# A change to a kernel

A Trainium2 kernel in raw Bass. Each change is traced through the code before it is run; then its result is given, and at the end why.

## The inputs

The reference program's inputs, by name, type and shape:

~~~text
x: float32 [64, 128, 512]
cond_512: float32 [64, 256]
L0_cond_k_aff_w: float32 [512, 256]
L0_cond_k_aff_b: float32 [512]
L0_cond_k_w: float32 [512, 512]
L0_cond_k_b: float32 [512]
L0_cond_o_aff_w: float32 [512, 256]
L0_cond_o_aff_b: float32 [512]
L0_cond_o_w: float32 [512, 512]
L0_cond_o_b: float32 [512]
L1_cond_W_dec: float32 [256, 15390]
L1_cond_b_dec: float32 [15390]
L1_cond_V: float32 [30, 512]
~~~

## The kernel

This version passes the check below. Parts that the changes do not touch are left out, as marked.

~~~python
import concourse.bass as bass
from concourse import mybir
from contextlib import ExitStack
def cond_resid_kernel(
    nc: bass.Bass,
    x: bass.AP,
    cond: bass.AP,
    k_aff_w: bass.AP,
    k_aff_b: bass.AP,
    k_w: bass.AP,
    k_b: bass.AP,
    o_aff_w: bass.AP,
# ... lines 13 to 19 left out
):
# ... lines 21 to 25 left out
    B, N, F = x.shape
    S = cond.shape[1]
    K = V.shape[0]
    H = 16
    D = F // H
    P = 128
    Q = 4
    T = B // Q
    KT = F // P
    ST = S // P
    TOK = Q * N
    GG = N // 8
# ... lines 38 to 41 left out
    KP = 32
    SCALE = float(D) ** -0.5
    EPS = 1e-8
    SK, DK, SO, DO = range(4)
    NPAR = 4 * KT * Q
    ctx = ExitStack()
    with ctx:
        def sb(name, shape, dt=f32):
            return ctx.enter_context(nc.sbuf_tensor(name, shape, dt))
        def sem(name):
            return ctx.enter_context(nc.semaphore(name))
# ... lines 53 to 60 left out
        pr = cut(2048)
        vt = cut(2048)
# ... lines 63 to 65 left out
        an = cut(2048)
        kq = pr
        yb = turned
        aq = kn
# ... lines 70 to 75 left out
        v_v = vt.rearrange("p (g q d) -> p g q d", g=GG, q=Q)
        aq_v = aq.rearrange("p (h c n) -> p h c n", h=H, n=2)
        an_v = an.rearrange("p (q m n) -> p m q n", m=KT, q=Q)
        yb_v = yb.rearrange("p (q f) -> p q f", q=Q)
        xtok_v = xtok.rearrange("p (q f) -> p q f", q=Q)
        xtb_v = xtb.rearrange("p (s m q n) -> p s m q n", s=3, m=KT, q=Q)
        hi = sb("hi", [P, KT, TOK], f32r)
        lo = sb("lo", [P, KT, TOK], f32r)
# ... lines 84 to 89 left out
        par = sb("par", [P, T, NPAR])
        ubias = sb("ubias", [P, T])
        ust = sb("ust", [P, KT, Q, KP])
        z_hi = sb("z_hi", [P, N], f32r)
        z_lo = sb("z_lo", [P, N], f32r)
# ... lines 95 to 97 left out
        ident = sb("ident", [P, P])
        own = sb("own", [P, 2])
        aff_b = sb("aff_b", [P, 2, KT])
        bias = sb("bias", [P, 2, KT])
        bdec = sb("bdec", [P, KT, K])
        wlast = sb("wlast", [P, ST, KP])
# ... lines 104 to 109 left out
        sty2 = ust[:, :, :, :].rearrange("p (w f) q k -> p w (f q k)", w=2).rearrange("p w (f b) -> p w f b", b=B)
# ... lines 111 to 114 left out
        w_sq = [a.rearrange("p (t o) -> p t o", t=KT) for a in (turned, vt)]
# ... lines 116 to 122 left out
        us = [a.rearrange("p (t q k) -> p t q k", t=T, q=Q)
              for a in (turned, kq, turned, kq)]
        u_dram = nc.dram_tensor("u_scratch", [T, P, KT, Q, KP], f32)
        Gp = ctx.enter_context(nc.psum_tensor("Gp", [P, 4, TOK], f32))
        Wp = ctx.enter_context(nc.psum_tensor("Wp", [P, 4, TOK], f32))
        def g_bank(j):
            return Gp[:, j, :]
        def w_bank(j):
            return Wp[:, j, :]
        ld_cond, ld_aff, ld_small, ld_bias, ld_v = (
            sem(n) for n in ("ld_cond", "ld_aff", "ld_small", "ld_bias", "ld_v"))
        ld_w = [sem("ld_wk"), sem("ld_wo")]
        ld_wc = [sem(f"ld_wc{n}") for n in range(NC)]
        st_u = [sem(f"st_u{n}") for n in range(4)]
        cleared_ident, made_ident, made_own, padded = (
            sem(n) for n in ("cleared_ident", "made_ident", "made_own", "padded"))
        zeroed = sem("zeroed")
        pe_ct, act_ct = sem("pe_ct"), sem("act_ct")
        pe_aff, act_aff = sem("pe_aff"), sem("act_aff")
        pe_sty, dve_sty, act_sty = sem("pe_sty"), sem("dve_sty"), sem("act_sty")
        pe_w, act_whi, act_wsq, dve_wlo = sem("pe_w"), sem("act_whi"), sem("act_wsq"), sem("dve_wlo")
        pe_dem, dve_dem = sem("pe_dem"), sem("dve_dem")
        dve_sum, act_root, dve_newton = sem("dve_sum"), sem("act_root"), sem("dve_newton")
        dve_zlo = sem("dve_zlo")
        act_vhi, dve_vlo = sem("act_vhi"), sem("dve_vlo")
        pe_ul, act_ul = sem("pe_ul"), sem("act_ul")
        pe_u, act_u, pe_ut, dve_u, dve_pad = (
            sem(n) for n in ("pe_u", "act_u", "pe_ut", "dve_u", "dve_pad"))
        x_in = sem("x_in")
        u_in = sem("u_in")
        k0_moved, k0_placed, cleared_p = sem("k0_moved"), sem("k0_placed"), sem("cleared_p")
        k_moved, k_moved_pool = sem("k_moved"), sem("k_moved_pool")
        k_placed, k_placed_pool = sem("k_placed"), sem("k_placed_pool")
        a_moved, a_moved_pool = sem("a_moved"), sem("a_moved_pool")
        stored = [sem(f"stored{b}") for b in range(Q)]
        pe_t, pe_q, pe_s, pe_v, pe_pv, pe_o, pe_z, pe_y, pe_x = (
# ... lines 159 to 164 stand in the diff
            sem(n) for n in ("dve_sub", "dve_rsum", "dve_inv", "dve_prob", "dve_turned"))
        dve_lo, dve_max, dve_bp, dve_alo, dve_x1, dve_kp, dve_y = (
            sem(n) for n in ("dve_lo", "dve_max", "dve_bp", "dve_alo", "dve_x1", "dve_kp", "dve_y"))
        def steps(eng, body):
            for t in range(T + 1):
                body(t, t % 3, t < T - 1, t < T, t >= 1)
        def later(t):
            return t >= 2
        def place(n):
            return n % NC
        def chunks_there(n):
            return sum(place(k) == place(n) for k in range(n + 1))
        def chunk_before(n):
            return max((k for k in range(n) if place(k) == place(n)), default=None)
# ... lines 179 to 190 stand in the diff
        @block.sync
        def _(sp):
            sp.dma_start(cond_sb, cond[:, :]).then_inc(ld_cond, 16)
            for w, a in enumerate((k_aff_w, o_aff_w)):
                sp.dma_start(aff_in[:, w], a.rearrange("(t p) s -> p t s", p=P)).then_inc(ld_aff, 16)
            for w, a in enumerate((k_aff_b, o_aff_b)):
                sp.dma_start(aff_b[:, w, :], a.rearrange("(t p) -> p t", p=P),
                             allow_slow_non_contiguous=True).then_inc(ld_small, 16)
            sp.dma_start(w_in[0], k_w.rearrange("(t p) i -> p t i", p=P)).then_inc(ld_w[0], 16)
            sp.dma_start(xtok_v, x[0:Q].rearrange("q n f -> n q f")).then_inc(x_in, 16)
            for w, a in enumerate((k_b, o_b)):
                sp.dma_start(bias[:, w, :], a.rearrange("(t p) -> p t", p=P),
# ... lines 203 to 230 left out
            def body(t, r, nxt, cur, prev):
                if prev and t < T - 2:
                    load_x(t + 2)
                if nxt and prev:
                    sp.wait_ge(act_k, 4 * (t + 2))
                    for n in range(KS):
# ... lines 237 to 239 left out
                        sp.dma_start(group(kq, q, k), group(kn, k, q)).then_inc(k_moved, 16)
                if nxt:
                    sp.wait_ge(pe_s, 4 * (t + 1))
                    sp.wait_ge(dve_kp, t + 2)
                    for q in range(2):
                        p = slice(32 * q, 32 * (q + 1))
                        sp.dma_start(bds[p, q, :], kp[p, :, :, :].rearrange("p g c e -> p (g c e)"))\
                          .then_inc(k_placed, 16)
# ... lines 248 to 254 stand in the diff
                    if prev:
                        sp.wait_ge(act_ahi, 4 * t)
                        sp.wait_ge(dve_alo, 4 * t)
                    for n in range(AS):
                        k, q = n // Q, n % Q
                        sp.dma_start(group(an, k, q), group(aq, q, k)).then_inc(a_moved, 16)
                if cur:
                    if prev:
# ... lines 263 to 266 left out
                    sp.dma_start(ust[:, :, :, :], u_dram[t]).then_inc(u_in, 16)
                if prev:
                    for b in range(Q):
                        y_there(sp, t - 1, b)
                        sp.dma_start(out[Q * (t - 1) + b], yb_v[:, b, :]).then_inc(stored[b], 16)
            steps(sp, body)
            for b in range(Q):
                sp.wait_ge(stored[b], 16 * T)
        @block.gpsimd
        def _(pool):
            pool.memset(ident[:, :], 0.0).then_inc(cleared_ident, 1)
            pool.wait_ge(cleared_ident, 1)
            pool.affine_select(out=ident[:, :], in_=ident[:, :], compare_op=ALU.not_equal, fill=1.0, base=0,
# ... lines 280 to 287 left out
            for q in range(Q):
                pool.dma_start(blast[KP * q:KP * q + K, :], b_dec[F * K:(F + 1) * K].rearrange("(k a) -> k a", a=1))\
                    .then_inc(ld_v, 16)
                pool.dma_start(v_rep[KP * q:KP * q + K, :], V[:, :]).then_inc(ld_v, 16)
            pool.memset(k_diag[:, 0:4096], 0.0).then_inc(zeroed, 1)
            pool.wait_ge(act_k, 4)
            for n in range(16):
                k, q = n // Q, n % Q
                pool.dma_start(group(kq, q, k), group(kn, k, q)).then_inc(k0_moved, 16)
# ... lines 297 to 300 left out
            for q in range(Q):
                p = slice(32 * q, 32 * (q + 1))
                pool.dma_start(bds[p, q, :], kp[p, :, :, :].rearrange("p g c e -> p (g c e)")).then_inc(k0_placed, 16)
            def body(t, r, nxt, cur, prev):
                if nxt:
                    pool.wait_ge(act_k, 4 * (t + 2))
                    pool.wait_ge(dve_turned, 2 * t + 1)
                    for n in range(KS if prev else 0, 16):
# ... lines 309 to 311 left out
                        pool.dma_start(group(kq, q, k), group(kn, k, q)).then_inc(k_moved_pool, 16)
                if not prev:
                    pool.memset(p_diag[:, NC * 4 * CC:8192], 0.0).then_inc(cleared_p, 1)
                    for n in range(2 * CH - NC, 2 * CH):
                        pool.wait_ge(pe_u, n + 1)
                        pool.memset(p_diag[:, 4 * CC * place(n):4 * CC * (place(n) + 1)], 0.0).then_inc(cleared_p, 1)
                if nxt:
                    pool.wait_ge(pe_s, 4 * (t + 1))
                    pool.wait_ge(dve_kp, t + 2)
                    for q in range(2, Q):
# ... lines 322 to 328 stand in the diff
                    if prev:
                        pool.wait_ge(act_ahi, 4 * t)
                        pool.wait_ge(dve_alo, 4 * t)
                    for n in range(AS, 16):
# ... lines 333 to 338 stand in the diff
            pe.wait_ge(ld_cond, 16)
            for s in range(ST):
                last = pe.transpose(w_bank(0)[:, s * B:(s + 1) * B], cond_sb[:, s * P:(s + 1) * P], ident[0:B, 0:B])
            last.then_inc(pe_ct, 1)
            pe.wait_ge(ld_aff, 32)
            for w in range(2):
                for s in range(ST):
                    for f in range(KT):
                        last = pe.transpose(g_bank(2 * w + s)[:, f * P:(f + 1) * P],
                                            aff_in[:, w, f, s * P:(s + 1) * P], ident[:, :])
                    last.then_inc(pe_aff, 1)
            pe.wait_ge(act_ct, 1)
            for w in range(2):
                pe.wait_ge(act_aff, 2 * w + 2)
                for f in range(KT):
                    for s in range(ST):
                        last = pe.matmul(w_bank(w)[:, f * B:(f + 1) * B], aff_t[:, w, s, f * P:(f + 1) * P],
# ... lines 356 to 366 left out
            def transpose_u(pair, groups):
                pe.wait_ge(act_u, CH * (pair + 1))
                for n in groups:
                    bank = (g_bank, w_bank)[pair](n % 4)
                    if n >= 4:
                        pe.wait_ge(dve_u, 2 * (8 * pair + n - 3))
                    for k in range(4 * n, min(4 * n + 4, K)):
                        last = pe.transpose(bank[:, (k % 4) * P:(k % 4 + 1) * P],
                                            u_raw.rearrange("p (i k) -> p i k", k=K)[:, :, k], ident[:, :])
                    last.then_inc(pe_ut, 1)
            def demodulation(w, o):
# ... lines 378 to 380 left out
                for i in range(KT):
                    last = pe.matmul(w_bank(w)[:, o * B:(o + 1) * B], w_sq[w][:, i, o * P:(o + 1) * P],
# ... lines 383 to 385 left out
            def project(w, tiles, bank, done, bank_free, part_ready, part_used=None):
                for i in range(KT):
                    part_ready(i)
                    for m in tiles:
                        if i == 0:
                            bank_free(m)
                        for n, (a, b) in enumerate(((w_hi, hi), (w_hi, lo), (w_lo, hi))):
# ... lines 393 to 398 left out
            def turn_weights(w, i):
                for o in range(KT):
                    last = pe.transpose(g_bank(i)[:, o * P:(o + 1) * P], w_in[w][:, o, i * P:(i + 1) * P],
                                        ident[:, :])
# ... lines 403 to 407 left out
            for i in range(KT):
                pe.wait_ge(dve_wlo, i + 1)
                for q in range(Q):
                    last = pe.transpose(g_bank(i)[:, q * N:(q + 1) * N], xtok_v[:, q, i * P:(i + 1) * P], ident[:, :])
# ... lines 412 to 414 left out
            for m in range(KT):
# ... lines 416 to 421 left out
                project(0, (m,), g_bank, pe_q, bank_free, part_ready, pe_hilo if m == 3 else None)
# ... lines 423 to 437 left out
            for q in range(Q):
                for s in range(ST):
                    last = pe.matmul(w_bank(0)[KP * q:KP * (q + 1), 0:T], wlast[:, s, :],
# ... lines 441 to 445 left out
            def body(t, r, nxt, cur, prev):
                def turn_x(n, tiles):
                    pe.wait_ge(x_in, 16 * (n + 1))
                    for i in tiles:
                        if n == 1:
                            pe.wait_ge(act_ul, 1)
                        elif n == 2:
                            pe.wait_ge(dve_u, 32)
                        elif i < 3:
                            pe.wait_ge(dve_x1, 4 * (t - 1) + i + 1)
                        for q in range(Q):
                            last = pe.transpose(w_bank(i)[:, q * N:(q + 1) * N], xtok_v[:, q, i * P:(i + 1) * P],
                                                ident[:, :])
# ... lines 459 to 461 left out
                if cur:
# ... lines 463 to 468 left out
                    for j in range(4):
                        if later(t):
                            y_there(pe, t - 2, j)
                        elif prev:
                            pe.wait_ge(act_aq, 4 * (t - 1) + j + 1)
                        else:
                            pe.wait_ge(dve_u, 16)
                        for g in range(4 * j, 4 * j + 4):
                            for c in range(4):
                                last = pe.matmul(g_bank(j)[32 * c:32 * (c + 1), (g % 4) * P:(g % 4 + 1) * P],
                                                 kp[:, g, c, :], bd_scores[:, :, g, c, :],
                                                 start=True, stop=True)
                        last.then_inc(pe_s, 1)
                    for j in range(4):
# ... lines 483 to 492 stand in the diff
                    def part_ready(i):
                        if 0 in tiles:
                            pe.wait_ge(act_hi, 4 * (t + 1) + i + 1)
                            pe.wait_ge(dve_lo, 4 * (t + 1) + i + 1)
                    project(0, tiles, w_bank, pe_q, bank_free, part_ready, pe_hilo if 3 in tiles else None)
                if nxt:
                    k_projection(0)
                    if not prev:
                        pe.wait_ge(dve_sub, 4)
                        u_chunk(CH)
                        u_chunk(CH + 1)
                    k_projection(1)
                    if not prev:
                        u_chunk(CH + 2)
                        u_chunk(CH + 3)
                    k_projection(2, 3)
                if prev:
                    def bank_free(m):
                        if nxt:
                            pe.wait_ge(act_k, 4 * (t + 1) + m + 1)
# ... lines 513 to 523 stand in the diff
                        if i == 0:
                            bank_free(m)
                        for n, (a, b) in enumerate(((w_hi, hi), (w_hi, lo), (w_lo, hi))):
                            last = pe.matmul(w_bank(m), a[1][:, i, m * P:(m + 1) * P], b[:, i, :],
                                             start=(i == 0 and n == 0), stop=(i == KT - 1 and n == 2))
                        if i == KT - 1:
                            last.then_inc(pe_o, 1)
                    for i in range(3):
                        o_part(0, i)
# ... lines 533 to 544 left out
                if cur:
                    pe.wait_ge(act_v, 4 * (t + 1))
                    for j in range(4):
                        if j % 2 == 0:
                            pe.wait_ge(dve_bp, 2 * t + j // 2 + 1)
                            pe.wait_ge(act_bp, 2 * t + j // 2 + 1)
                        for g in range(4 * j, 4 * j + 4):
                            for q in range(Q):
                                last = pe.matmul(g_bank(j)[32 * q:32 * (q + 1), (g % 4) * P:(g % 4 + 1) * P],
                                                 v_v[:, g, q, :], bd_probs[:, :, g, q, :], start=True, stop=True)
                        last.then_inc(pe_pv, 1)
                if not prev:
                    transpose_u(1, range(4, 8))
# ... lines 558 to 588 stand in the diff
                            last = pe.matmul(g_bank(b), zs[p, :], vs[p, :], start=False, stop=(n == 2),
# ... lines 590 to 595 stand in the diff
        @block.scalar
        def _(act):
            act.wait_ge(pe_ct, 1)
            act.activation(ct[:, :, :].rearrange("p s b -> p (s b)"), w_bank(0)[:, 0:ST * B], ACT.Copy)\
                .then_inc(act_ct, 1)
            for n in range(4):
                act.wait_ge(pe_aff, n + 1)
                act.activation(aff_t[:, n // 2, n % 2, :], g_bank(n), ACT.Copy).then_inc(act_aff, 1)
            act.wait_ge(ld_small, 32)
            for w in range(2):
                act.wait_ge(pe_sty, w + 1)
                for f in range(KT):
                    last = act.activation(sty2[:, w, f, :], w_bank(w)[:, f * B:(f + 1) * B], ACT.Square,
                                          bias=aff_b[:, w, f:f + 1])
                last.then_inc(act_sty, 1)
            def raw_u(n):
# ... lines 612 to 615 left out
                act.activation(u_raw[:, ch * CC:(ch + 1) * CC], u_bank(n)[:, 0:CC], ACT.Copy)\
                    .then_inc(act_u, 1)
            def weight_parts(w, i):
                act.wait_ge(pe_w, 4 * w + i + 1)
                act.activation(w_hi[w][:, i, :], g_bank(i), ACT.Copy).then_inc(act_whi, 1)
                act.activation(w_sq[w][:, i, :], g_bank(i), ACT.Square).then_inc(act_wsq, 1)
# ... lines 622 to 624 left out
            def first_k_out(m):
                act.wait_ge(pe_q, m + 1)
                for q in range(Q):
                    n = (DK * KT + m) * Q + q
                    last = act.activation(kn_v[:, m, q, :], g_bank(m)[:, q * N:(q + 1) * N], ACT.Identity,
                                          bias=bias[:, 0, m:m + 1], scale=par[:, 0, n:n + 1])
# ... lines 631 to 635 left out
            for i in range(KT):
                act.wait_ge(pe_t, i + 1)
                for q in range(Q):
                    n = i * Q + q
                    last = act.activation(hi[:, i, q * N:(q + 1) * N], g_bank(i)[:, q * N:(q + 1) * N],
                                          ACT.Copy, scale=par[:, 0, n:n + 1])
                last.then_inc(act_hi, 1)
                act.activation(xtb_v[:, 0, i].rearrange("p q n -> p (q n)"), g_bank(i), ACT.Identity,
                               bias=bias[:, 1, i:i + 1]).then_inc(act_xtb, 1)
# ... lines 645 to 663 left out
            act.activation(ubias[:, :], w_bank(0)[:, 0:T], ACT.Identity, bias=blast[:, :]).then_inc(act_ul, 1)
            act.activation(v_hi[:, :], v_rep, ACT.Copy).then_inc(act_vhi, 1)
# ... lines 666 to 668 left out
            def factor(t, kind, i, q):
                n = (kind * KT + i) * Q + q
                return par[:, t, n:n + 1]
            def body(t, r, nxt, cur, prev):
                def result_moved():
                    act.wait_ge(a_moved, 16 * AS * t)
                    act.wait_ge(a_moved_pool, 16 * (16 - AS) * t)
                def styled_hi(n, i):
                    act.wait_ge(pe_t, 4 * n + i + 1)
                    for q in range(Q):
                        last = act.activation(hi[:, i, q * N:(q + 1) * N], w_bank(i)[:, q * N:(q + 1) * N],
                                              ACT.Copy, scale=factor(n, SK, i, q))
                    last.then_inc(act_hi, 1)
                def x_with_bias(n, i):
                    act.wait_ge(dve_lo, 4 * n + i + 1)
                    act.activation(xtb_v[:, n % 3, i].rearrange("p q n -> p (q n)"), w_bank(i), ACT.Identity,
                                   bias=bias[:, 1, i:i + 1]).then_inc(act_xtb, 1)
                if not prev:
                    act.wait_ge(pe_q, 4)
                    for i in range(KT):
# ... lines 689 to 716 stand in the diff
                    elif i < KT - 1:
                        act.wait_ge(pe_hilo, 3 * (t + 1) + i + 1)
                    else:
                        act.wait_ge(pe_q, 4 * (t + 2))
                    for q in range(Q):
                        last = act.activation(hi[:, i, q * N:(q + 1) * N], an_v[:, i, q, :], ACT.Copy,
                                              scale=factor(t - 1, SO, i, q))
                    last.then_inc(act_ahi, 1)
                if nxt:
                    if prev:
                        result_moved()
                    else:
                        act.wait_ge(k0_moved, 256)
                    k_out(0)
                    if not prev:
                        raw_u(CH)
                        raw_u(CH + 1)
                    k_out(1)
# ... lines 735 to 741 stand in the diff
                    k_out(2)
# ... lines 743 to 748 stand in the diff
                if cur:
                    if not prev:
                        act.wait_ge(cleared_p, NC + 1)
                    for h in range(2):
                        act.wait_ge(dve_turned, 2 * t + h + 1)
                        c = slice(1024 * h, 1024 * (h + 1))
                        for q in range(DQ, Q):
                            p = slice(32 * q, 32 * (q + 1))
                            last = act.activation(bdp[p, q, c], turned[p, c], ACT.Copy)
                        last.then_inc(act_bp, 1)
                    if nxt:
# ... lines 760 to 767 stand in the diff
                                       g_bank(j).rearrange("p (c h n) -> p h c n", c=16, h=H), ACT.Copy)\
                            .then_inc(act_aq, 1)
                ahead = t + 2 < T
                if ahead:
                    act.wait_ge(pe_q, 4 * (t + 2))
                    if prev:
                        act.wait_ge(pe_o, 4 * t)
                    styled_hi(t + 2, 0)
                if prev:
# ... lines 777 to 798 stand in the diff
                    x_with_bias(t + 2, 0)
                    styled_hi(t + 2, 3)
                    for i in range(1, KT):
                        x_with_bias(t + 2, i)
            steps(act, body)
        @block.vector
        def _(dve):
            dve.wait_ge(made_ident, 1)
            dve.tensor_reduce(own[:, :], ident[:, :].rearrange("p (a n) -> p n a", n=2), axis=AX.X, op=ALU.add)\
                .then_inc(made_own, 1)
            dve.wait_ge(made_own, 1)
            pv = par[:, :, :].rearrange("p t (k f q) -> p k f t q", k=4, f=KT)
            dve.wait_ge(ld_small, 32)
            for w in range(2):
                dve.wait_ge(act_sty, w + 1)
                for f in range(KT):
                    last = dve.tensor_scalar(pv[:, (SK, SO)[w], f],
                                             w_bank(w)[:, f * B:(f + 1) * B].rearrange("p (t q) -> p t q", q=Q),
                                             aff_b[:, w, f:f + 1], None, ALU.add)
                last.then_inc(dve_sty, 1)
            def weight_lo(w):
                for i in range(KT):
                    dve.wait_ge(act_wsq, 4 * w + i + 1)
                    dve.tensor_tensor(w_lo[w][:, i, :], g_bank(i), w_hi[w][:, i, :].bitcast(f32), ALU.subtract)\
                        .then_inc(dve_wlo, 1)
            def add_eps(w):
                dve.wait_ge(pe_dem, w + 1)
                dve.tensor_scalar(dem[:, w, :], w_bank(w)[:, 0:KT * B], EPS, None, ALU.add).then_inc(dve_sum, 1)
            def demodulate(w):
# ... lines 828 to 830 left out
                dve.tensor_tensor(root[:, w, :], inv[:, w, :], inv[:, w, :], ALU.mult).then_inc(dve_newton, 1)
                dve.wait_ge(dve_newton, 4 * w + 2)
                dve.tensor_tensor(root[:, w, :], root[:, w, :], dem[:, w, :], ALU.mult).then_inc(dve_newton, 1)
                dve.wait_ge(dve_newton, 4 * w + 3)
                dve.tensor_scalar(root[:, w, :], root[:, w, :], -0.5, 1.5, ALU.mult, ALU.add).then_inc(dve_newton, 1)
                dve.wait_ge(dve_newton, 4 * w + 4)
                for f in range(KT):
                    c = slice(f * B, (f + 1) * B)
                    last = dve.tensor_tensor(pv[:, (DK, DO)[w], f],
                                             inv[:, w, c].rearrange("p (t q) -> p t q", q=Q),
                                             root[:, w, c].rearrange("p (t q) -> p t q", q=Q), ALU.mult)
                last.then_inc(dve_dem, 1)
            def u_with_bias(pair):
                for n in range(8):
                    ks = min(4, K - 4 * n)
                    dve.wait_ge(pe_ut, 8 * pair + n + 1)
                    bank = (g_bank, w_bank)[pair](n % 4)
# ... lines 848 to 852 left out
            def pad_u(pair):
                for h in range(2):
                    dve.memset(us[2 * pair + h][:, :, :, K:KP], 0.0).then_inc(dve_pad, 1)
            weight_lo(0)
            for i in range(KT):
                dve.wait_ge(act_xtb, i + 1)
                for q in range(Q):
                    c = slice(q * N, (q + 1) * N)
                    n = i * Q + q
                    last = dve.scalar_tensor_tensor(out=lo[:, i, c], in0=g_bank(i)[:, c], scalar=par[:, 0, n:n + 1],
                                                    in1=hi[:, i, c].bitcast(f32), op0=ALU.mult, op1=ALU.subtract)
# ... lines 864 to 877 left out
            dve.tensor_tensor(v_lo[:, :], v_rep, v_hi[:, :].bitcast(f32), ALU.subtract).then_inc(dve_vlo, 1)
            dve.wait_ge(dve_dem, 2)
            dve.wait_ge(act_ul, 1)
            def factor(t, kind, i, q):
                n = (kind * KT + i) * Q + q
                return par[:, t, n:n + 1]
# ... lines 884 to 887 left out
            def body(t, r, nxt, cur, prev):
                def styled_lo(n, i):
                    dve.wait_ge(act_hi, 4 * n + i + 1)
                    for q in range(Q):
                        c = slice(q * N, (q + 1) * N)
                        last = dve.scalar_tensor_tensor(out=lo[:, i, c], in0=w_bank(i)[:, c],
                                                        scalar=factor(n, SK, i, q),
                                                        in1=hi[:, i, c].bitcast(f32),
                                                        op0=ALU.mult, op1=ALU.subtract)
                    last.then_inc(dve_lo, 1)
                def row_maxima(j):
                    dve.wait_ge(pe_s, 4 * t + j + 1)
                    dve.tensor_reduce(rmax[:, 16 * j:16 * (j + 1)],
                                      g_bank(j).rearrange("p (a h n) -> p a n h", h=H, n=2), axis=AX.X, op=ALU.max)\
                        .then_inc(dve_max, 1)
                def attended_lo(i):
                    dve.wait_ge(act_ahi, 4 * (t - 1) + i + 1)
                    for q in range(Q):
                        c = slice(q * N, (q + 1) * N)
                        last = dve.scalar_tensor_tensor(out=lo[:, i, c], in0=an_v[:, i, q, :],
                                                        scalar=factor(t - 1, SO, i, q),
                                                        in1=hi[:, i, c].bitcast(f32),
                                                        op0=ALU.mult, op1=ALU.subtract)
                    last.then_inc(dve_alo, 1)
# ... lines 912 to 914 left out
                if cur:
# ... lines 916 to 921 left out
                    elif not later(t):
                        dve.wait_ge(st_u[3], 16)
                    dve.wait_ge(dve_kp, t + 1)
                    for j in range(4):
                        dve.wait_ge(dve_max, 4 * t + j + 1)
                        c = slice(512 * j, 512 * (j + 1))
                        dve.tensor_tensor(by_token(pr[:, c]), by_token(g_bank(j)), along_heads(rmax[:, 16 * j:16 * (j + 1)]),
                                          ALU.subtract).then_inc(dve_sub, 1)
                    for h in range(2):
                        dve.wait_ge(act_exp, 2 * t + h + 1)
# ... lines 932 to 948 stand in the diff
                        dve.tensor_tensor(by_token(pr[:, c]), by_token(pr[:, c]), along_heads(rown[:, 32 * h:32 * (h + 1)]),
                                          ALU.mult).then_inc(dve_prob, 1)
                        if prev and nxt and h == 0:
                            attended_lo(0)
                def copy_kp():
                    if prev:
                        dve.wait_ge(k_moved, 16 * KS * t)
                    dve.wait_ge(k_moved_pool, 16 * (16 - KS) * t + 256)
                    dve.wait_ge(pe_v, 4 * (t + 1))
                    if prev:
                        dve.wait_ge(k_placed, 32 * t)
                        dve.wait_ge(k_placed_pool, 32 * t)
                    dve.tensor_copy(kp[:, :, :, :].rearrange("p g c (h n) -> p h (g c) n", n=2), kq_v).then_inc(dve_kp, 1)
                def turn(h):
# ... lines 963 to 971 stand in the diff
                            dve.wait_ge(stored[b], 16 * (t - 1))
                    elif not prev:
                        dve.wait_ge(st_u[0], 16)
                    else:
                        dve.wait_ge(st_u[2], 16)
                    turn(0)
                    turn(1)
                if prev and nxt:
                    attended_lo(3)
# ... lines 981 to 983 left out
                if cur:
                    for h in range(2):
                        dve.wait_ge(dve_turned, 2 * t + h + 1)
                        c = slice(1024 * h, 1024 * (h + 1))
                        for q in range(DQ):
                            p = slice(32 * q, 32 * (q + 1))
                            last = dve.tensor_copy(bdp[p, q, c], turned[p, c])
                        last.then_inc(dve_bp, 1)
                if not prev:
                    dve.wait_ge(act_bp, 2)
                    dve.wait_ge(dve_bp, 2)
# ... lines 995 to 997 left out
                def first_layer(m):
                    dve.wait_ge(pe_o, 4 * (t - 1) + m + 1)
                    for q in range(Q):
                        x1 = xtb_v[:, (r + 2) % 3, m, q, :]
                        last = dve.scalar_tensor_tensor(out=x1, in0=w_bank(m)[:, q * N:(q + 1) * N],
                                                        scalar=factor(t - 1, DO, m, q), in1=x1,
                                                        op0=ALU.mult, op1=ALU.add)
                    last.then_inc(dve_x1, 1)
                if prev:
                    for m in range(3):
                        first_layer(m)
                if nxt and prev:
                    copy_kp()
                if prev:
                    first_layer(3)
# ... lines 1013 to 1038 stand in the diff
_INS = ['x', 'cond_512', 'L0_cond_k_aff_w', 'L0_cond_k_aff_b', 'L0_cond_k_w', 'L0_cond_k_b', 'L0_cond_o_aff_w',
        'L0_cond_o_aff_b', 'L0_cond_o_w', 'L0_cond_o_b', 'L1_cond_W_dec', 'L1_cond_b_dec', 'L1_cond_V']
def kernel(**inputs):
    import numpy as _np
    import concourse.bacc as _bacc
    from concourse import mybir as _mybir
    from concourse.bass_utils import run_bass_kernel_spmd as _run
    nc = _bacc.Bacc("TRN2", target_bir_lowering=False, num_devices=1)
# ... lines 1047 to 1056 left out
~~~

## The check

Each version is built for the chip and then run in the instruction-level simulator with its race detector on. The run must end, and the outputs must be finite and agree with the reference within bounds. A version can fail by a data race, a semaphore race, a deadlock, NaN or inf, wrong values, a read of memory that it has not written, or a refusal by the build. The simulator fills memory that was never written with NaN and refuses most reads of bytes that still belong to an earlier tile.

## Change 1, to the kernel above

~~~diff
--- before.py
+++ after.py
@@ -159,6 +159,7 @@
             sem(n) for n in ("pe_t", "pe_q", "pe_s", "pe_v", "pe_pv", "pe_o", "pe_z", "pe_y", "pe_x"))
         pe_hilo = sem("pe_hilo")
         pe_an, act_an, dve_an = sem("pe_an"), sem("act_an"), sem("dve_an")
+        pool_scaled, pool_alo = sem("pool_scaled"), sem("pool_alo")
         act_hi, act_xtb, act_k, act_v, act_exp, act_aq, act_ahi, act_z, act_y, act_bp = (
             sem(n) for n in ("act_hi", "act_xtb", "act_k", "act_v", "act_exp", "act_aq", "act_ahi", "act_z", "act_y", "act_bp"))
         dve_sub, dve_rsum, dve_inv, dve_prob, dve_turned = (
@@ -179,12 +180,17 @@
         def u_bank(n):
             return w_bank(2 + n % 2) if n < CH else g_bank(n % 2)
         def y_by_act(t):
-            return 2 if t == T - 1 else 1
+            return 2 if t >= T - 2 else 1
         def y_there(eng, t, b):
             if b < y_by_act(t):
-                eng.wait_ge(act_y, t + 1 + b)
+                eng.wait_ge(act_y, max(t, 2 * t - T + 2) + 1 + b)
             else:
-                eng.wait_ge(dve_y, 3 * t + b + 1 - y_by_act(t))
+                eng.wait_ge(dve_y, min(3 * t, 2 * t + T - 2) + b + 1 - y_by_act(t))
+        def lo_there(eng, t, i):
+            if t == T - 2:
+                eng.wait_ge(pool_alo, i + 1)
+            else:
+                eng.wait_ge(dve_alo, 4 * (t if t < T - 1 else T - 2) + i + 1)
         def group(a, part, col):
             return a[D * part:D * (part + 1), TOK * col:TOK * (col + 1)]
         block = ctx.enter_context(nc.Block())
@@ -248,7 +254,7 @@
                 if not prev:
                     store_u(3)
                     store_u(2)
-                if nxt:
+                if t < T - 2:
                     sp.wait_ge(act_aq, 4 * (t + 1))
                     if not prev:
                         sp.wait_ge(pe_ut, 16)
@@ -322,7 +328,7 @@
                         p = slice(32 * q, 32 * (q + 1))
                         pool.dma_start(bds[p, q, :], kp[p, :, :, :].rearrange("p g c e -> p (g c e)"))\
                             .then_inc(k_placed_pool, 16)
-                if nxt:
+                if t < T - 2:
                     pool.wait_ge(act_aq, 4 * (t + 1))
                     if not prev:
                         pool.wait_ge(pe_ut, 16)
@@ -333,6 +339,17 @@
                         k, q = n // Q, n % Q
                         pool.dma_start(group(an, k, q), group(aq, q, k)).then_inc(a_moved_pool, 16)
             steps(pool, body)
+            t = T - 2
+            for i in range(KT):
+                pool.wait_ge(act_ahi, 4 * t + i + 1)
+                for q in range(Q):
+                    n = (SO * KT + i) * Q + q
+                    last = pool.tensor_scalar(an_v[:, i, q, :], an_v[:, i, q, :], par[:, t, n:n + 1], None, ALU.mult)
+                last.then_inc(pool_scaled, 1)
+                pool.wait_ge(pool_scaled, i + 1)
+                pool.tensor_tensor(lo[:, i, :].rearrange("p (q n) -> p q n", q=Q), an_v[:, i, :, :],
+                                   hi[:, i, :].bitcast(f32).rearrange("p (q n) -> p q n", q=Q), ALU.subtract)\
+                    .then_inc(pool_alo, 1)
         @block.tensor
         def _(pe):
             pe.wait_ge(made_ident, 1)
@@ -483,10 +500,20 @@
                         if nxt:
                             pe.wait_ge(act_xtb, 4 * (t + 1) + j + 1)
                             pe.wait_ge(dve_lo, 4 * (t + 1) + j + 1)
+                        else:
+                            pe.wait_ge(act_an, j + 1)
                         for g in range(4 * j, 4 * j + 4):
                             last = pe.transpose(w_bank(j)[:, (g % 4) * P:(g % 4 + 1) * P],
                                                 kp[:, g, :, :].rearrange("p c e -> p (c e)"), ident[:, :])
                         last.then_inc(pe_v, 1)
+                def regroup(n):
+                    pe.wait_ge(act_aq, 4 * (n + 1))
+                    for q in range(Q):
+                        p = slice(D * q, D * (q + 1))
+                        for k in range(4):
+                            last = pe.matmul(w_bank(q)[D * k:D * (k + 1), :], ident[p, p], group(aq, q, k),
+                                             start=True, stop=True)
+                        last.then_inc(pe_an, 1)
                 def k_projection(*tiles):
                     def bank_free(m):
                         pe.wait_ge(act_v, 4 * t + m + 1)
@@ -513,11 +540,11 @@
                         elif cur:
                             pe.wait_ge(act_v, 4 * t + m + 1)
                         else:
-                            pe.wait_ge(act_an, 2)
+                            pe.wait_ge(act_an, 4 + 2)
                             pe.wait_ge(dve_an, 2)
                     def part_ready(i):
                         pe.wait_ge(act_ahi, 4 * (t - 1) + i + 1)
-                        pe.wait_ge(dve_alo, 4 * (t - 1) + i + 1)
+                        lo_there(pe, t - 1, i)
                     def o_part(m, i):
                         if m == 0:
                             part_ready(i)
@@ -558,31 +585,37 @@
                 if t + 2 < T:
                     turn_x(t + 2, range(3))
                 if prev:
-                    pe.wait_ge(dve_x1, 4 * t)
+                    z_bank = w_bank(3) if nxt else g_bank(3)
                     pe.wait_ge(u_in, 16 * t)
+                    if nxt:
+                        pe.wait_ge(dve_x1, 4 * t)
+                    elif cur:
+                        pe.wait_ge(act_aq, 4 * (t + 1))
+                    else:
+                        y_there(pe, t - 2, 3)
                     for i in range(KT):
+                        if not nxt:
+                            pe.wait_ge(dve_x1, 4 * (t - 1) + i + 1)
                         for q in range(Q):
-                            last = pe.matmul(w_bank(3)[KP * q:KP * (q + 1), 0:N], ust[:, i, q, :],
+                            last = pe.matmul(z_bank[KP * q:KP * (q + 1), 0:N], ust[:, i, q, :],
                                              xtb_v[:, (r + 2) % 3, i, q, :], start=(i == 0), stop=(i == KT - 1))
                     last.then_inc(pe_z, 1)
+                    if cur and not nxt:
+                        regroup(t)
                     for b in range(Q):
                         if cur:
                             pe.wait_ge(act_aq, 4 * t + b + 1)
                         else:
                             y_there(pe, t - 2, b)
+                        if not nxt and b == 3:
+                            pe.wait_ge(act_z, t)
+                            pe.wait_ge(dve_zlo, t)
                         for i in range(KT):
                             last = pe.matmul(g_bank(b)[:, i * P:(i + 1) * P], xtb_v[:, (r + 2) % 3, i, b, :], ident[:, :],
                                              is_transpose=True, start=(i == 0), stop=False, skip_group_check=True)
                         last.then_inc(pe_x, 1)
                     pe.wait_ge(act_z, t)
                     pe.wait_ge(dve_zlo, t)
-                    if cur and not nxt:
-                        for q in range(Q):
-                            p = slice(D * q, D * (q + 1))
-                            for k in range(4):
-                                last = pe.matmul(w_bank(q)[D * k:D * (k + 1), :], ident[p, p], group(aq, q, k),
-                                                 start=True, stop=True)
-                            last.then_inc(pe_an, 1)
                     for n, (zs, vs) in enumerate(((z_hi, v_hi), (z_hi, v_lo), (z_lo, v_hi))):
                         for b in range(Q):
                             p = slice(KP * b, KP * (b + 1))
@@ -590,6 +623,8 @@
                                              skip_group_check=True)
                             if n == 2:
                                 last.then_inc(pe_y, 1)
+                    if t == T - 2:
+                        regroup(t)
                 if t + 2 < T:
                     turn_x(t + 2, (3,))
             steps(pe, body)
@@ -689,28 +724,32 @@
                         styled_hi(1, i)
                     for i in range(KT):
                         x_with_bias(1, i)
-                if cur:
-                    if prev:
-                        act.wait_ge(pe_pv, 4 * t)
+                def v_out(j):
+                    act.wait_ge(pe_v, 4 * t + j + 1)
+                    act.activation(vt[:, 512 * j:512 * (j + 1)], w_bank(j), ACT.Copy).then_inc(act_v, 1)
+                def exponential(h):
+                    act.wait_ge(dve_sub, 4 * t + 2 * h + 2)
+                    c = slice(1024 * h, 1024 * (h + 1))
+                    act.activation(pr[:, c], pr[:, c], ACT.Exp, scale=SCALE).then_inc(act_exp, 1)
+                if cur and prev:
+                    act.wait_ge(pe_pv, 4 * t)
+                if nxt:
                     for j in range(4):
-                        act.wait_ge(pe_v, 4 * t + j + 1)
-                        act.activation(vt[:, 512 * j:512 * (j + 1)], w_bank(j), ACT.Copy).then_inc(act_v, 1)
+                        v_out(j)
                 def k_out(m):
                     act.wait_ge(pe_q, 4 * (t + 1) + m + 1)
                     for q in range(Q):
                         last = act.activation(kn_v[:, m, q, :], w_bank(m)[:, q * N:(q + 1) * N], ACT.Identity,
                                               bias=bias[:, 0, m:m + 1], scale=factor(t + 1, DK, m, q))
                     last.then_inc(act_k, 1)
-                if cur:
-                    for h in range(2):
-                        act.wait_ge(dve_sub, 4 * t + 2 * h + 2)
-                        c = slice(1024 * h, 1024 * (h + 1))
-                        act.activation(pr[:, c], pr[:, c], ACT.Exp, scale=SCALE).then_inc(act_exp, 1)
+                if nxt:
+                    exponential(0)
+                    exponential(1)
                 def attended_hi(i):
                     if i == 0 and cur and not nxt:
-                        result_moved()
+                        act.wait_ge(act_an, 4)
                     if i == 0 and not cur:
-                        act.wait_ge(act_an, 2)
+                        act.wait_ge(act_an, 4 + 2)
                         act.wait_ge(dve_an, 2)
                     if not nxt:
                         act.wait_ge(pe_o, 4 * (t - 1))
@@ -735,7 +774,25 @@
                     if not prev:
                         raw_u(CH + 2)
                         raw_u(CH + 3)
-                if prev:
+                def y_out(n):
+                    if n == t - 1 and cur:
+                        act.wait_ge(dve_bp, 2 * (t + 1))
+                    for b in range(y_by_act(n)):
+                        act.wait_ge(pe_y, 4 * n + b + 1)
+                        if n >= 1:
+                            act.wait_ge(stored[b], 16 * n)
+                        act.activation(yb_v[:, b, :], g_bank(b), ACT.Copy).then_inc(act_y, 1)
+                if cur and not nxt:
+                    attended_hi(0)
+                    attended_hi(1)
+                    v_out(0)
+                    v_out(1)
+                    exponential(0)
+                    v_out(2)
+                    v_out(3)
+                    exponential(1)
+                    attended_hi(2)
+                elif prev:
                     for i in range(3):
                         attended_hi(i)
                 if nxt:
@@ -743,6 +800,8 @@
                     k_out(3)
                 if prev:
                     attended_hi(3)
+                if not cur:
+                    y_out(t - 2)
                 if not prev:
                     for n in range(CH + 4, 2 * CH):
                         raw_u(n)
@@ -760,8 +819,8 @@
                         if prev:
                             act.wait_ge(k_moved, 16 * KS * t)
                         act.wait_ge(k_moved_pool, 16 * (16 - KS) * t + 256)
-                    elif prev:
-                        result_moved()
+                    else:
+                        act.wait_ge(pe_an, 4)
                     for j in range(4):
                         act.wait_ge(pe_pv, 4 * t + j + 1)
                         act.activation(aq_v[:, :, 16 * j:16 * (j + 1), :],
@@ -777,22 +836,17 @@
                     act.wait_ge(pe_z, t)
                     if later(t):
                         act.wait_ge(pe_y, 4 * (t - 1))
-                    act.activation(z_hi[:, :], w_bank(3)[:, 0:N], ACT.Identity, bias=ubias[:, t - 1:t]).then_inc(act_z, 1)
+                    z_bank = w_bank(3) if nxt else g_bank(3)
+                    act.activation(z_hi[:, :], z_bank[:, 0:N], ACT.Identity, bias=ubias[:, t - 1:t]).then_inc(act_z, 1)
                 if ahead:
                     styled_hi(t + 2, 1)
                     styled_hi(t + 2, 2)
-                if cur and not nxt:
-                    for q in range(2):
-                        act.wait_ge(pe_an, q + 1)
+                if prev and (nxt or not cur):
+                    y_out(t - 1)
+                if cur and not ahead:
+                    for q in range(Q if nxt else 2):
+                        act.wait_ge(pe_an, 4 * (t - T + 2) + q + 1)
                         act.activation(an[:, TOK * q:TOK * (q + 1)], w_bank(q), ACT.Copy).then_inc(act_an, 1)
-                if prev:
-                    if cur:
-                        act.wait_ge(dve_bp, 2 * (t + 1))
-                    for b in range(y_by_act(t - 1)):
-                        act.wait_ge(pe_y, 4 * (t - 1) + b + 1)
-                        if later(t):
-                            act.wait_ge(stored[b], 16 * (t - 1))
-                        act.activation(yb_v[:, b, :], g_bank(b), ACT.Copy).then_inc(act_y, 1)
                 if ahead:
                     if prev:
                         act.wait_ge(pe_x, 4 * t)
@@ -932,17 +986,11 @@
                         dve.tensor_reduce(rsum[:, 32 * h:32 * (h + 1)],
                                           pr[:, 1024 * h:1024 * (h + 1)].rearrange("p (a h n) -> p a n h", h=H, n=2),
                                           axis=AX.X, op=ALU.add).then_inc(dve_rsum, 1)
-                    if not nxt:
-                        attended_lo(0)
-                        attended_lo(1)
                     dve.wait_ge(dve_rsum, 2 * t + 2)
                     dve.reciprocal(rinv[:, :, :], rsum[:, :, :]).then_inc(dve_inv, 1)
                     dve.wait_ge(dve_inv, 2 * t + 1)
                     dve.tensor_tensor(rown[:, :, :], rinv[:, :, :],
                                       own[:, :].unsqueeze(1).to_broadcast([P, GG * Q, 2]), ALU.mult).then_inc(dve_inv, 1)
-                    if not nxt:
-                        attended_lo(2)
-                        attended_lo(3)
                     dve.wait_ge(dve_inv, 2 * t + 2)
                     for h in range(2):
                         c = slice(1024 * h, 1024 * (h + 1))
@@ -963,9 +1011,19 @@
                     dve.wait_ge(dve_prob, 2 * t + h + 1)
                     c = slice(1024 * h, 1024 * (h + 1))
                     dve.transpose(turned[:, c], pr[:, c]).then_inc(dve_turned, 1)
+                def y_out(n):
+                    if n == t - 1 and cur:
+                        dve.wait_ge(act_bp, 2 * (t + 1))
+                    for b in range(y_by_act(n), Q):
+                        dve.wait_ge(pe_y, 4 * n + b + 1)
+                        if n >= 1:
+                            dve.wait_ge(stored[b], 16 * n)
+                        dve.tensor_copy(yb_v[:, b, :], g_bank(b)).then_inc(dve_y, 1)
                 if prev:
                     for i in range(KT) if not cur else (1, 2) if nxt else ():
                         attended_lo(i)
+                if not cur:
+                    y_out(t - 2)
                 if cur:
                     if later(t):
                         for b in range(Q):
@@ -1013,26 +1071,21 @@
                 ahead = t + 2 < T
                 if ahead:
                     styled_lo(t + 2, 0)
+                if cur and not nxt:
+                    for q in range(2, Q):
+                        dve.wait_ge(pe_an, 4 + q + 1)
+                        dve.tensor_copy(an[:, TOK * q:TOK * (q + 1)], w_bank(q)).then_inc(dve_an, 1)
                 if prev:
                     dve.wait_ge(act_z, t)
-                    dve.scalar_tensor_tensor(out=z_lo[:, :], in0=w_bank(3)[:, 0:N], scalar=ubias[:, t - 1:t],
+                    z_bank = w_bank(3) if nxt else g_bank(3)
+                    dve.scalar_tensor_tensor(out=z_lo[:, :], in0=z_bank[:, 0:N], scalar=ubias[:, t - 1:t],
                                              in1=z_hi[:, :].bitcast(f32), op0=ALU.add, op1=ALU.subtract)\
                         .then_inc(dve_zlo, 1)
                 if ahead:
                     styled_lo(t + 2, 1)
                     styled_lo(t + 2, 2)
-                if cur and not nxt:
-                    for q in range(2, Q):
-                        dve.wait_ge(pe_an, q + 1)
-                        dve.tensor_copy(an[:, TOK * q:TOK * (q + 1)], w_bank(q)).then_inc(dve_an, 1)
-                if prev:
-                    if cur:
-                        dve.wait_ge(act_bp, 2 * (t + 1))
-                    for b in range(y_by_act(t - 1), Q):
-                        dve.wait_ge(pe_y, 4 * (t - 1) + b + 1)
-                        if later(t):
-                            dve.wait_ge(stored[b], 16 * (t - 1))
-                        dve.tensor_copy(yb_v[:, b, :], g_bank(b)).then_inc(dve_y, 1)
+                if prev and (nxt or not cur):
+                    y_out(t - 1)
                 if ahead:
                     styled_lo(t + 2, 3)
             steps(dve, body)
~~~

### Trace

1. Hunks in order.
   - New semaphores `pool_scaled`, `pool_alo`.
   - `y_by_act` is 2 for T-2 and T-1; the counts in `y_there` change; `lo_there` is new.
   - SP and Pool drop the `aq`→`an` moves of trip T-2.
   - A Pool tail scales `an` in place and writes `lo`.
   - PE: V transposes of T-1 wait on `act_an`. `regroup` fills W banks in T-2 and T-1. The z product uses `g_bank(3)` in T-1 and T.
   - ACT: `v_out`, `exponential` and `y_out` become functions, trip T-1 is reordered, and there are four `an` copies in T-2 and two in T-1.
   - DVE: no `attended_lo` in T-1, y of T-2 moves to trip T, and the `an` copies come before z_lo.

2. Y counts. ACT gives one increment per step for 0..T-3, then two and two. Before T-3 there are T-3, and `max(T-3, T-4)` = T-3. Before T-2 there are T-2, and both arms give T-2. Before T-1 there are T, and `2t-T+2` = T. For DVE, before T-2: 3T-6 from both arms; before T-1: 3T-6+2 = 3T-4, from `2t+T-2`. All of them agree.

3. Are the dropped moves still waited for? `result_moved` remains under `if nxt: if prev`, so its last use is t = T-2, which needs T-2 batches; moves run in trips 0..T-3, exactly T-2 of them. In T-1 the old uses became `act.wait_ge(act_an, 4)` and `act.wait_ge(pe_an, 4)`. The first `pe_ut` wait sits in trip 0, which still moves for the loop lengths that the code's later trips imply.

4. `regroup(T-2)` in W banks 0..3. Who last read them? The o-projection result is read by `first_layer`; PE waited `dve_x1, 4 * t`. z in `w_bank(3)` is read by ACT and DVE; PE waited `act_z`, `dve_zlo` before the y products. No `turn_x` runs in T-2. Its input needs `act_aq, 4 * (n + 1)` = 4(T-1), present. ACT then waits `pe_an` 1..4 and writes all of `an`. Old readers of `an` are `attended_hi` (ACT itself) and DVE `attended_lo` of data T-3, for which PE waited `dve_alo` 4(T-3)+i+1 before this regroup. The DMA writes of T-3 were waited for by `result_moved`. The copies are ordered.

5. `aq` at T-1 is overwritten after `pe_an >= 4`, so the T-2 regroup has finished reading it. The V transposes into `w_bank(j)` wait `act_an, j + 1`, the copy that read that bank.

6. The Pool tail. It waits `act_ahi` 4(T-2)+i+1, which comes from trip T-1. ACT had read `an_v[:, i]` by then, so in-place scaling does not disturb `hi`. Is `lo` free? ACT waited `pe_o, 4 * (t - 1)` = 4(T-2) before that increment, and the o-projection of trip T-2 follows the K projection in PE order, so all `lo` readers are done. The Trainium skill says a Pool instruction reading another core's output needs a wait; here partitions coincide, and `pool_scaled, i + 1` is waited for besides. Operands are all SBUF, two tensor inputs plus a [P,1] scalar: legal for this engine, no PSUM. The values are (an·scale) − hi, the same two fp32 operations as the DVE form.

7. Can `an` be overwritten in T-1 under the Pool? PE `part_ready` calls `lo_there(pe, T-2, i)`, that is `pool_alo, i + 1`, up to 4. `regroup(T-1)` follows, and ACT and DVE copies wait `pe_an` 5..8. Thus Pool reads precede them. `hi` and `lo` in trip T are written after `pe_o` 4(T-1), again behind `pool_alo`. DVE skips four increments, so data T-1 reaches 4(T-2)+i+1, which `lo_there` names.

8. z in `g_bank(3)`, trip T-1. The PV result there is read by ACT; PE waits `act_aq, 4 * (t + 1)`. z readers are ACT, then DVE after `act_z`. The x transpose for b = 3 waits `act_z` and `dve_zlo`, so neither overwrite nor bank collision arises; banks 0..2 wait `act_aq` 4t+b+1. The zero region cleared by z's start holds nothing live. In trip T, `y_there(pe, T-2, 3)` guards z, and each b is guarded likewise.

9. Does `regroup(T-1)` before the x transposes endanger anything? W banks hold o results; PE waited `dve_x1` through i = 3, 4(T-1) in total, before it. Since z left W, nothing else remains. Could it cycle? DVE waits `pe_an` 7, 8, then `act_z`; ACT does z_hi first, then its copies; PE needs only `act_aq` for regroup. PE reaches b = 3 and waits for z_lo, which DVE reaches after the regroup. No cycle.

10. ACT order in T-1: ahi0, ahi1, v0, v1, exp0, v2, v3, exp1, ahi2, ahi3. v0..v3 need PE V transposes, whose own wait is `act_an`, issued in T-2. exp needs `dve_sub`, fed by `pe_s`, which precedes V on PE. PE's o parts need `act_ahi` 3 and `act_v`, both reached without PE's later work. In T-1 DVE no longer waits on `act_ahi`. No deadlock appears.

11. y of T-2 is held in G banks until trip T. ACT and DVE call `y_out(t - 2)` after the attended parts, with `stored[b]` 16(T-2), met by SP in trip T-2. SP waits for this y at the end of its T-1 trip, after the `ust` load has been issued, so PE's `u_in` 16T does not hang on it. Lines 263 to 266, that load's waits, are left out.

12. `yb` is `turned`, and the `act_bp`/`dve_bp` wait is skipped for n = t-2. ACT in T-1 waited `pe_pv` 4T, which PE issued after `dve_bp` 2T. DVE waited `pe_an` 7, after `act_aq` 4T, which follows ACT's own `act_bp`. Both reads of `turned` are therefore past. Then `y_out(T-1)` waits `stored[b]` 16(T-1), so y of T-2 is out before being replaced.

13. `act_an` totals 4+2 and `dve_an` 2, matching `4 + 2` and 2 in trip T in both `bank_free` and `attended_hi`. Each semaphore has one incrementing engine.

14. No fault was found. The riskiest access is the Pool scaling `an` in place while ACT and DVE later refill it; it is closed by `lo_there(pe, t - 1, i)` before `regroup`. What remains is the hidden SP wait lines and the builder's acceptance of an f32r output from Pool. A pass is forecast.

Verdict before the run: it passes the check (chance of passing: 87 in 100).

### Result

The version passed the check. It also gave the right result on a Trainium2 chip.

## Why change 1 passed

A near version failed with a data race:

~~~text
PsumBankConflict: PSUM bank conflict (core 0): PE WRITE(Wp) and the earlier DVE READ(Wp) both use PSUM bank 7, partitions 0-31, and nothing orders them: the earlier instruction is DVE instruction #195 and engine PE is only synchronized with DVE instructions through #190.
[cut]
~~~

From that version to this one:

~~~diff
--- before.py
+++ after.py
@@ -586,10 +586,15 @@
                     turn_x(t + 2, range(3))
                 if prev:
-                    z_bank = w_bank(3) if nxt or not cur else g_bank(3)
+                    z_bank = w_bank(3) if nxt else g_bank(3)
                     pe.wait_ge(u_in, 16 * t)
-                    if cur and not nxt:
+                    if nxt:
+                        pe.wait_ge(dve_x1, 4 * t)
+                    elif cur:
                         pe.wait_ge(act_aq, 4 * (t + 1))
+                    else:
+                        y_there(pe, t - 2, 3)
                     for i in range(KT):
-                        pe.wait_ge(dve_x1, 4 * (t - 1) + i + 1)
+                        if not nxt:
+                            pe.wait_ge(dve_x1, 4 * (t - 1) + i + 1)
                         for q in range(Q):
                             last = pe.matmul(z_bank[KP * q:KP * (q + 1), 0:N], ust[:, i, q, :],
@@ -603,5 +608,5 @@
                         else:
                             y_there(pe, t - 2, b)
-                        if cur and not nxt and b == 3:
+                        if not nxt and b == 3:
                             pe.wait_ge(act_z, t)
                             pe.wait_ge(dve_zlo, t)
@@ -832,5 +837,5 @@
                     if later(t):
                         act.wait_ge(pe_y, 4 * (t - 1))
-                    z_bank = w_bank(3) if nxt or not cur else g_bank(3)
+                    z_bank = w_bank(3) if nxt else g_bank(3)
                     act.activation(z_hi[:, :], z_bank[:, 0:N], ACT.Identity, bias=ubias[:, t - 1:t]).then_inc(act_z, 1)
                 if ahead:
@@ -1073,5 +1078,5 @@
                 if prev:
                     dve.wait_ge(act_z, t)
-                    z_bank = w_bank(3) if nxt or not cur else g_bank(3)
+                    z_bank = w_bank(3) if nxt else g_bank(3)
                     dve.scalar_tensor_tensor(out=z_lo[:, :], in0=z_bank[:, 0:N], scalar=ubias[:, t - 1:t],
                                              in1=z_hi[:, :].bitcast(f32), op0=ALU.add, op1=ALU.subtract)\
~~~

The easiest place to break is the z product. `first_layer(m)` reads `w_bank(m)` for m = 0 to 3, and in the trips with `nxt` z starts writing `w_bank(3)`, which is bank 7. The passing version therefore waits `pe.wait_ge(dve_x1, 4 * t)` before the first z matmul, so `first_layer(3)` has finished.

The near version kept `w_bank(3)` for `nxt or not cur` but waited only `dve_x1, 4 * (t - 1) + i + 1` inside the loop. Its i = 0 matmul could thus write bank 7 before `first_layer(3)` had read it. The message reports that pair of accesses: a PE write of Wp in bank 7 after a DVE read, #195, with PE synchronized only through #190. Likely #195 is the last instruction of `first_layer(3)` and #190 the last of `first_layer(2)`, with `copy_kp` between.

The passing version keeps the per-i waits only where z goes to `g_bank(3)`. There the start is held by `act_aq, 4 * (t + 1)` or `y_there(pe, t - 2, 3)`. The b == 3 transpose waits for `act_z` and `dve_zlo`, so both z readers finish first.

The deciding rule, that two engines on one PSUM bank and quadrant must be ordered, comes from the message and the PSUM skill page.

The trace in hindsight. Steps 4, 8 and 9 decide it. Step 4 names `dve_x1, 4 * t` in T-2; step 8 gives the guards of z in `g_bank(3)`; step 9 counts 4(T-2)+4 = 4(T-1) before `regroup`. The recounts of step 2 (3T-6, then 3T-4) and step 13 (4+2 and 2) hold.

Step 14 ranked the Pool scaling of `an` as riskiest, while the near version broke at the z bank; both are closed in the trace. The result settles the doubt about Pool writing an f32r output. Step 11 left the waits before the `ust` load unseen, and step 3 guessed at the loop length; the run shows no fault from either.

To carry over. When one wait for all tiles is split into waits per tile, check which bank the first write starts in: if a later tile's reader still uses that bank, the per-tile wait orders the operand but not the overwrite.
